# A change to a kernel

A Trainium2 kernel in Tile for eight cores. Each change is traced through the code before it is run; then its result is given, and at the end why.

## The inputs

From the reference program:

~~~python
kernel_name = 'mk_adj_resnorm_d1_adj_r2_447996'
_drawn_inputs = setup_float32
def setup_float32(seed: int=0):
    np.random.seed(seed)
    _w = jnp.asarray
    def _rec_inputs():
        import jax
        import jax.numpy as jnp
        _gk = jax.random.key(0)
        x = -0.0001538 + 1 * jax.random.normal(jax.random.fold_in(_gk, 1), (32, 256, 384), jnp.float32)
        _a = jax.random.bernoulli(jax.random.fold_in(_gk, 2), 0.03125, (32, 256, 256))
        _a = jnp.logical_or(_a, jnp.swapaxes(_a, -1, -2))
        _a = jnp.logical_or(_a, jnp.eye(256, dtype=bool))
        _af = _a.astype(jnp.float32)
        _af = _af * jax.random.uniform(jax.random.fold_in(_gk, 3), (32, 256, 256), jnp.float32, 0.05, 4.42607)
        adj = _af
        return (x, adj)
    x, adj = _rec_inputs()
    def _L0_gnn_setup():
        import jax, jax.numpy as jnp
        import numpy as np
        NUM_HEADS = 12
        HIDDEN = 384
        HEAD = HIDDEN // NUM_HEADS
        SCALE = HIDDEN ** (-0.5)
        key = jax.random.key(0)
        ks = jax.random.split(key, 8)
        B, N = (16, 256)
        std = HIDDEN ** (-0.5)
        return {'x': jax.random.normal(ks[0], (B, N, HIDDEN), dtype=jnp.float32), 'encoding_bias': jax.random.normal(ks[1], (B, N, N), dtype=jnp.float32), 'Wq': jax.random.normal(ks[2], (HIDDEN, HIDDEN), dtype=jnp.float32) * std, 'Wk': jax.random.normal(ks[3], (HIDDEN, HIDDEN), dtype=jnp.float32) * std, 'Wv': jax.random.normal(ks[4], (HIDDEN, HIDDEN), dtype=jnp.float32) * std, 'bv': jax.random.normal(ks[5], (HIDDEN,), dtype=jnp.float32) * 0.01, 'Wo': jax.random.normal(ks[6], (HIDDEN, HIDDEN), dtype=jnp.float32) * std, 'bo': jax.random.normal(ks[7], (HIDDEN,), dtype=jnp.float32) * 0.01}
    _L0_gnn_all = _L0_gnn_setup()
    _L0_gnn_in = {k: v for k, v in _L0_gnn_all.items() if k in ('Wq', 'Wk', 'Wv', 'bv', 'Wo', 'bo')}
    del _L0_gnn_all
    return {'x': x, 'adj': adj, 'L0_gnn_Wq': _L0_gnn_in['Wq'], 'L0_gnn_Wk': _L0_gnn_in['Wk'], 'L0_gnn_Wv': _L0_gnn_in['Wv'], 'L0_gnn_bv': _L0_gnn_in['bv'], 'L0_gnn_Wo': _L0_gnn_in['Wo'], 'L0_gnn_bo': _L0_gnn_in['bo']}
def setup_float32(seed=0):
    import zlib
    import numpy as np
    out = dict(_drawn_inputs(seed))
    spreads = {}
    factors = {'L0_gnn_bv': 5.199, 'L0_gnn_bo': 5.737}
    for name, (base, spread) in spreads.items():
        noise = np.random.default_rng([zlib.crc32(name.encode()), seed]).standard_normal(out[name].shape)
        drawn = base * np.exp(spread * noise) if base else spread * noise
        out[name] = jnp.asarray(drawn.astype(out[name].dtype))
    for name, factor in factors.items():
        out[name] = (out[name] * factor).astype(out[name].dtype)
    return out
def setup_inputs():
    return {k: jnp.asarray(v).astype(jnp.bfloat16) for k, v in setup_float32(0).items()}
~~~

## The kernel

This version passes the check below.

~~~python
import concourse.bass as bass
from concourse import mybir
from concourse.libnrt import (
    PhysicalAddress,
    get_dma_mask_from_physical,
    logical_to_physical_core_id,
)
from concourse.masks import make_identity
BF16 = mybir.dt.bfloat16
F32 = mybir.dt.float32
ALU = mybir.AluOpType
AF = mybir.ActivationFunctionType
ENG = mybir.EngineType
N_CORES = 8
B, N, H = 32, 256, 384
WARM = 5
HEADS, HD = 12, 32
VW = HD + 2
E_HI, R_LO, R_HI = 1e13, 1e-30, 1e15
BPC = B // N_CORES
SCALE = H ** -0.5
EPS = 1e-5
def input_shard_spec():
    return {}
def bcast(ap, shape):
    return ap.broadcast_to(shape)
def kernel(tc, ins, outs):
    nc = tc.nc
    x, adj, out = ins["x"], ins["adj"], outs[0]
    w_in = {k: ins["L0_gnn_W" + k] for k in "qkvo"}
    with (
        tc.sbuf_pool(name="const", bufs=1) as const,
        tc.sbuf_pool(name="work", bufs=3) as work,
        tc.sbuf_pool(name="small", bufs=4) as small,
        tc.psum_pool(name="ps_s", bufs=1) as ps_s,
        tc.psum_pool(name="ps_o", bufs=1) as ps_o,
        tc.psum_pool(name="ps_m", bufs=3) as ps_m,
    ):
        ident = const.tile([128, 128], BF16, name="ident")
        make_identity(nc, ident[:])
        zero = const.tile([128, 512], BF16, name="zero")
        nc.vector.memset(zero[:], 0.0)
        mhalf = const.tile([128, 2], F32, name="mhalf")
        nc.gpsimd.memset(mhalf[:], -0.5)
        xa = const.tile([128, BPC, 2, H], BF16, name="xa")
        xs = [xa[:, b] for b in range(BPC)]
        xb = [const.tile([128, 2, H], BF16, name=f"xb{b}") for b in range(BPC)]
        adja = const.tile([128, BPC, 2, N], BF16, name="adja")
        adjs = [adja[:, b] for b in range(BPC)]
        recs = const.tile([128, BPC * 3, 8, 2], F32, name="recs")
        esum = const.tile([128, 2 * BPC], F32, name="esum")
        ajunk = const.tile([128, 2 * N], BF16, name="ajunk")
        okall = const.tile([128, N_CORES], F32, name="okall")
        okme = okall[:, 0:1]
        ones = const.tile([128, 1], F32, name="ones")
        nc.gpsimd.memset(okall[:], 1.0)
        nc.gpsimd.memset(ones[:], 1.0)
        wa = {k: const.tile([128, 3, H], BF16, name=f"w{k}") for k in "qkvo"}
        bvb = const.tile([128, H], BF16, name="bvb")
        bob = const.tile([128, H], BF16, name="bob")
        def load_w(eng, k, lo, hi):
            eng.dma_start(
                out=wa[k][:, lo:hi], in_=w_in[k][lo * 128 : hi * 128, :].rearrange("(o p) i -> p o i", p=128)
            )
        def load_x(eng, rank, lo, hi):
            eng.dma_start(
                out=xa[:, lo:hi],
                in_=x[rank * BPC + lo : rank * BPC + hi].rearrange("b (p t) h -> p b (t h)", t=2),
            )
        def load_adj(eng, rank, lo, hi):
            eng.dma_start(
                out=adja[:, lo:hi],
                in_=adj[rank * BPC + lo : rank * BPC + hi].rearrange("b (p t) m -> p b (t m)", t=2),
            )
        nc.gpsimd.dma_start(out=bvb[:], in_=ins["L0_gnn_bv"][:].unsqueeze(0).broadcast_to([128, H]))
        nc.gpsimd.dma_start(out=bob[:], in_=ins["L0_gnn_bo"][:].unsqueeze(0).broadcast_to([128, H]))
        for arm in tc.SwitchCoreId([ENG.SP, ENG.Activation], n=128):
            rank = arm.logical % 8
            load_x(nc.sync, rank, 0, 1)
            load_w(nc.scalar, "q", 0, 1)
            load_w(nc.sync, "k", 0, 1)
            load_adj(nc.scalar, rank, 0, 1)
            load_w(nc.sync, "q", 1, 3)
            load_w(nc.sync, "k", 1, 3)
            load_w(nc.sync, "v", 0, 3)
            load_x(nc.sync, rank, 1, 2)
            load_adj(nc.sync, rank, 1, 2)
            load_w(nc.sync, "o", 0, 3)
            load_x(nc.sync, rank, 2, BPC)
            load_adj(nc.sync, rank, 2, BPC)
        v1 = [const.tile([128, 2, HEADS, VW], BF16, name=f"v1{b}") for b in range(BPC)]
        for b in range(BPC):
            nc.gpsimd.memset(v1[b][:, 0, :, HD:VW], 1.0)
            nc.gpsimd.memset(v1[b][:, 1, :, HD : HD + 1], 1.0)
            nc.gpsimd.memset(v1[b][:, 1, :, HD + 1 : VW], 0.0)
        xT = [const.tile([128, 3, N], BF16, name=f"xT{b}") for b in range(BPC)]
        wT = const.tile([128, 4, 3, H], BF16, name="wT")
        E = [const.tile([128, 2 * N], BF16, name=f"E{b}") for b in range(BPC)]
        qk = {(b, g): const.tile([128, 2, N], BF16, name=f"qk{b}{g}") for b in range(BPC) for g in range(3)}
        rounds = [(b, [t]) for b in range(BPC) for t in range(2)]
        every = [const.tile([128, N_CORES, len(ts) * H], BF16, name=f"every{r}") for r, (b, ts) in enumerate(rounds)]
        wslot = {k: i for i, k in enumerate("qkvo")}
        def transpose_w(parts):
            pt = ps_m.tile([128, len(parts), 3, 128], BF16, name="pm")
            for i, (k, o) in enumerate(parts):
                for ic in range(3):
                    nc.tensor.transpose(pt[:, i, ic, :], wa[k][:, o, ic * 128 : (ic + 1) * 128], ident[:])
            def evacuate(copies):
                for i, (k, o) in enumerate(parts):
                    copies[i % len(copies)](out=wT[:, wslot[k], :, o * 128 : (o + 1) * 128], in_=pt[:, i])
            return evacuate
        def transpose_x(b):
            pt = ps_m.tile([128, 3, N], BF16, name="pm")
            for ic in range(3):
                for t in range(2):
                    nc.tensor.transpose(
                        pt[:, ic, t * 128 : (t + 1) * 128], xs[b][:, t, ic * 128 : (ic + 1) * 128], ident[:]
                    )
            return lambda copy: copy(out=xT[b][:], in_=pt[:])
        def adj_exp(b):
            pt = ps_m.tile([128, 2, 2, 128], BF16, name="pm")
            for s in range(2):
                for t in range(2):
                    nc.tensor.transpose(
                        pt[:, s, t, :],
                        adjs[b][:, t, :].rearrange("p (m s) -> p s m", s=2)[:, s, :],
                        ident[:],
                    )
            return lambda: nc.scalar.activation(
                out=E[b][:],
                in_=pt[:].rearrange("p a b c -> p (a b c)"),
                func=AF.Exp,
                accum_out=esum[:, b : b + 1],
            )
        def project_qk(b, g):
            pq = ps_m.tile([128, 2, N], F32, name="pm")
            for i in range(2):
                for ic in range(3):
                    nc.tensor.matmul(
                        pq[:, i, :],
                        lhsT=wT[:, i, ic, g * 128 : (g + 1) * 128],
                        rhs=xT[b][:, ic, :],
                        start=ic == 0,
                        stop=ic == 2,
                    )
            return lambda copy: copy(out=qk[b, g][:], in_=pq[:])
        def project_v(b, s):
            pv = ps_m.tile([128, H], F32, name="pm")
            for ic in range(3):
                nc.tensor.matmul(
                    pv[:],
                    lhsT=xT[b][:, ic, s * 128 : (s + 1) * 128],
                    rhs=wT[:, 2, ic, :],
                    start=ic == 0,
                    stop=ic == 2,
                )
            return lambda: nc.vector.tensor_tensor(
                out=v1[b][:, s, :, 0:HD],
                in0=pv[:].rearrange("p (h d) -> p h d", d=HD),
                in1=bvb[:].rearrange("p (h d) -> p h d", d=HD),
                op=ALU.add,
            )
        def scores(b, g):
            ss = [ps_s.tile([128, 2, 2, N], F32, name=f"s_ps{hp}") for hp in range(2)]
            for s in range(2):
                for j in range(4):
                    r = slice(32 * j, 32 * j + 32)
                    nc.tensor.matmul(
                        ss[j // 2][:, j % 2, s, :],
                        lhsT=qk[b, g][r, 1, s * 128 : (s + 1) * 128],
                        rhs=qk[b, g][r, 0, :],
                        start=True,
                        stop=True,
                        tile_position=(32 * j, 0),
                    )
            return ss
        def new_pair(name):
            return [work.tile([128, 2, 2, N], BF16, name=name, bufs=6) for _ in range(2)]
        def exponent(ss, p_sb, hp, n):
            nc.scalar.activation(
                out=p_sb[hp][:].rearrange("p a b c -> p (a b) c")[:, :, n],
                in_=ss[hp][:].rearrange("p a b c -> p (a b) c")[:, :, n],
                func=AF.Exp,
                scale=SCALE,
            )
        def weigh(b, p_sb, p_w, hp, n, eng=None):
            weights = E[b][:].rearrange("p (b c) -> p b c", b=2)[:, :, n].unsqueeze(1)
            (eng or nc.vector).tensor_tensor(
                out=p_w[hp][:, :, :, n],
                in0=p_sb[hp][:, :, :, n],
                in1=weights.broadcast_to([128, 2, 2, n.stop - n.start]),
                op=ALU.mult,
            )
        def attend(b, g, pws, ts, bank=None):
            if bank is None:
                bank = ps_o.tile([128, 512], F32, name="po")[:]
            po = bank[:, 0 : 8 * VW].rearrange("p (a b) -> p a b", b=VW)
            for j in range(4):
                for t in ts:
                    for s in range(2):
                        nc.tensor.matmul(
                            po[:, t * 4 + j, :],
                            lhsT=pws[j // 2][:, j % 2, s, t * 128 : (t + 1) * 128],
                            rhs=v1[b][:, s, g * 4 + j, :],
                            start=s == 0,
                            stop=s == 1,
                        )
            on = work.tile([128, 8, HD], BF16, name="on", bufs=3)
            r = slice(4 * ts[0], 4 * ts[-1] + 4)
            rec = recs[:, b * 3 + g, r]
            nc.vector.reciprocal(out=rec, in_=po[:, r, HD:VW])
            def normalize():
                nc.vector.tensor_tensor(
                    out=on[:, r],
                    in0=po[:, r, 0:HD],
                    in1=rec[:, :, 0:1].broadcast_to([128, 4 * len(ts), HD]),
                    op=ALU.mult,
                )
            return bank, on, normalize
        def transpose_o(b, g, bank, on, ts):
            pt = bank[:, 384:512].bitcast(BF16).rearrange("p (t n) -> p t n", t=2)
            for t in ts:
                nc.tensor.transpose(pt[:, t, :], on[:, 4 * t : 4 * t + 4, :].rearrange("p h d -> p (h d)"), ident[:])
            tt = slice(ts[0], ts[-1] + 1)
            return lambda copy: copy(out=oTs[b][:, tt, g, :], in_=pt[:, tt])
        def project_out(b, t, py, parts):
            for c in parts:
                if c < 0:
                    nc.tensor.matmul(py[:], lhsT=ident[:], rhs=xb[b][:, t, :], start=True, stop=False)
                else:
                    nc.tensor.matmul(
                        py[:], lhsT=oTs[b][:, t, c, :], rhs=wT[:, 3, c, :], start=False, stop=c == 2
                    )
        def new_bank():
            return ps_m.tile([128, 512], F32, name="pm")[:]
        def new_out():
            return ps_m.tile([128, H], F32, name="pm")
        def statistics(py):
            st = small.tile([128, 6], F32, name="st")
            nc.vector.bn_stats(out=st[:], in_=py[:])
            return st
        def moments(st, shift=False):
            mv = small.tile([128, 2], F32, name="mv")
            nc.vector.bn_aggr(out=mv[:], in_=st[:])
            veps = small.tile([128, 1], F32, name="veps")
            rstd = small.tile([128, 1], F32, name="rstd")
            nc.gpsimd.tensor_scalar(veps[:], mv[:, 1:2], EPS, None, ALU.add)
            nc.gpsimd.tensor_tensor(out=rstd[:], in0=veps[:], in1=mhalf[:, 0:1], op=ALU.pow)
            if not shift:
                return mv, rstd
            nmr = small.tile([128, 1], F32, name="nmr")
            nc.gpsimd.tensor_scalar(nmr[:], mv[:, 0:1], rstd[:], -1.0, ALU.mult, ALU.mult)
            return mv, rstd, nmr
        def copy_out(py):
            ysb = work.tile([128, H], F32, name="ysb", bufs=4)
            nc.scalar.copy(out=ysb[:], in_=py[:])
            return ysb
        def layer_norm(st, ysb, res, t):
            mv, rstd = moments(st)
            nc.gpsimd.tensor_scalar(res[:, t, :], ysb[:], mv[:, 0:1], rstd[:], ALU.subtract, ALU.mult)
        for b in range(BPC):
            nc.gpsimd.tensor_tensor(
                out=xb[b][:], in0=xs[b][:], in1=bob[:].unsqueeze(1).broadcast_to([128, 2, H]), op=ALU.add
            )
        ress = [const.tile([128, 2, H], BF16, name=f"res{b}") for b in range(BPC)]
        oTs = [const.tile([128, 2, 3, 128], BF16, name=f"oT{b}") for b in range(BPC)]
        def exchange(cc, sem):
            b, ts = rounds[sem]
            cols = slice(ts[0] * H, (ts[-1] + 1) * H)
            tt = slice(ts[0], ts[-1] + 1)
            nc.sync.dma_start(out=out[b].rearrange("(p t) h -> p t h", t=2)[:, tt, :], in_=ress[b][:, tt, :])
            for arm in tc.SwitchCoreId([ENG.Pool, ENG.SP], n=128):
                rank = arm.logical % 8
                dst = logical_to_physical_core_id(arm.logical - rank, arm.node_id_4, trn_type="TRN2")
                if rank:
                    pa = PhysicalAddress.from_phys(dst)
                    cc.remote_dma(
                        every[sem][:, rank, :],
                        ress[b][:].rearrange("p t h -> p (t h)")[:, cols],
                        remote_sem=cc.sems[sem],
                        pid=pa.pnc,
                        routing_id=pa.rid,
                        dma_engine_mask=get_dma_mask_from_physical(arm.pa.phys, dst),
                    )
                else:
                    cc.wait_entry_barrier(synchronizes=[every[sem][:]])
                    inc = 0
                    for r in range(1, 8):
                        peer = logical_to_physical_core_id(arm.logical + r, arm.node_id_4, trn_type="TRN2")
                        inc += bin(get_dma_mask_from_physical(peer, dst)).count("1")
                    cc.wait_inc(cc.sems[sem], inc, acquire=[every[sem][:]])
                    nc.sync.dma_start(
                        out=out[:, :, :].rearrange("(r b) (p t) h -> p r b (t h)", b=BPC, t=2)[:, 1:, b, cols],
                        in_=every[sem][:, 1:, :],
                    )
        def check_adj(b):
            nc.scalar.activation(
                out=ajunk[:],
                in_=adjs[b].rearrange("p t m -> p (t m)"),
                func=AF.Exp,
                scale=-1.0,
                accum_out=esum[:, BPC + b : BPC + b + 1],
            )
        def check_rows():
            r, rh = (recs[:, :, :, i] for i in range(2))
            shape = [128, BPC * 3, 8]
            ge, ok, half, pad = (small.tile(shape, F32, name=n, bufs=1) for n in ("ge", "ok", "half", "pad"))
            okr = small.tile([128, 1], F32, name="okr", bufs=1)
            etop = small.tile([128, 1], F32, name="etop", bufs=1)
            nc.vector.tensor_scalar(ge[:], r, R_LO, None, ALU.is_ge)
            nc.vector.tensor_scalar(half[:], rh, 1.0 / 128, None, ALU.is_equal)
            nc.vector.scalar_tensor_tensor(ok[:], r, R_HI, ge[:], ALU.is_le, ALU.mult)
            nc.vector.scalar_tensor_tensor(pad[:], r, 1.0 / 256, half[:], ALU.is_equal, ALU.mult)
            nc.vector.tensor_reduce(out=etop[:], in_=esum[:], axis=mybir.AxisListType.X, op=ALU.max)
            nc.vector.tensor_tensor(out=ok[:], in0=ok[:], in1=pad[:], op=ALU.subtract)
            nc.vector.tensor_reduce(out=okr[:], in_=ok[:], axis=mybir.AxisListType.XY, op=ALU.min)
            nc.vector.scalar_tensor_tensor(okme, etop[:], E_HI, okr[:], ALU.is_le, ALU.mult)
        def exchange_ok(cc):
            for arm in tc.SwitchCoreId([ENG.Pool], n=128):
                rank = arm.logical % 8
                dst = logical_to_physical_core_id(arm.logical - rank, arm.node_id_4, trn_type="TRN2")
                if rank:
                    pa = PhysicalAddress.from_phys(dst)
                    cc.remote_dma(
                        okall[:, rank : rank + 1],
                        okme,
                        remote_sem=cc.sems[len(rounds)],
                        pid=pa.pnc,
                        routing_id=pa.rid,
                        dma_engine_mask=get_dma_mask_from_physical(arm.pa.phys, dst),
                    )
                else:
                    inc = 0
                    for r in range(1, 8):
                        peer = logical_to_physical_core_id(arm.logical + r, arm.node_id_4, trn_type="TRN2")
                        inc += bin(get_dma_mask_from_physical(peer, dst)).count("1")
                    cc.wait_inc(cc.sems[len(rounds)], inc, acquire=[okall[:]])
        def recompute(i):
            xi = work.tile([128, 2, H], BF16, name="f_x", bufs=1)
            ai = work.tile([128, 2, N], BF16, name="f_a", bufs=1)
            nc.sync.dma_start(out=xi[:], in_=x[bass.ds(i, 1)].rearrange("o (p t) h -> p (o t) h", t=2))
            nc.sync.dma_start(out=ai[:], in_=adj[bass.ds(i, 1)].rearrange("o (p t) m -> p (o t) m", t=2))
            xbi = work.tile([128, 2, H], BF16, name="f_xb", bufs=1)
            nc.gpsimd.tensor_tensor(
                out=xbi[:], in0=xi[:], in1=bob[:].unsqueeze(1).broadcast_to([128, 2, H]), op=ALU.add
            )
            xTi = work.tile([128, 3, N], BF16, name="f_xT", bufs=1)
            pt = ps_m.tile([128, 3, N], BF16, name="pm")
            for ic in range(3):
                for t in range(2):
                    nc.tensor.transpose(
                        pt[:, ic, t * 128 : (t + 1) * 128], xi[:, t, ic * 128 : (ic + 1) * 128], ident[:]
                    )
            nc.vector.tensor_copy(out=xTi[:], in_=pt[:])
            qki = work.tile([128, 3, 2, N], BF16, name="f_qk", bufs=1)
            for g in range(3):
                pq = ps_m.tile([128, 2, N], F32, name="pm")
                for w in range(2):
                    for ic in range(3):
                        nc.tensor.matmul(
                            pq[:, w, :],
                            lhsT=wT[:, w, ic, g * 128 : (g + 1) * 128],
                            rhs=xTi[:, ic, :],
                            start=ic == 0,
                            stop=ic == 2,
                        )
                nc.scalar.copy(out=qki[:, g], in_=pq[:])
            vi = work.tile([128, 2, H], BF16, name="f_v", bufs=1)
            for s in range(2):
                pv = ps_m.tile([128, H], F32, name="pm")
                for ic in range(3):
                    nc.tensor.matmul(
                        pv[:],
                        lhsT=xTi[:, ic, s * 128 : (s + 1) * 128],
                        rhs=wT[:, 2, ic, :],
                        start=ic == 0,
                        stop=ic == 2,
                    )
                nc.vector.tensor_tensor(out=vi[:, s], in0=pv[:], in1=bvb[:], op=ALU.add)
            resi = work.tile([128, 2, H], BF16, name="f_res", bufs=1)
            for t in range(2):
                on = work.tile([128, H], BF16, name="f_on", bufs=1)
                for g in range(3):
                    sp = [ps_s.tile([128, 2, 2, N], F32, name=f"s_ps{hp}") for hp in range(2)]
                    for j in range(4):
                        nc.tensor.matmul(
                            sp[j // 2][:, j % 2, 0, :],
                            lhsT=qki[32 * j : 32 * j + 32, g, 0, t * 128 : (t + 1) * 128],
                            rhs=qki[32 * j : 32 * j + 32, g, 1, :],
                            start=True,
                            stop=True,
                            tile_position=(32 * j, 0),
                        )
                    a = work.tile([128, 4, N], F32, name="f_s", bufs=1)
                    mx, big, den, keep = (
                        small.tile([128, 4, 1], F32, name=n, bufs=1) for n in ("f_mx", "f_big", "f_den", "f_keep")
                    )
                    for hp in range(2):
                        for m in range(2):
                            nc.vector.scalar_tensor_tensor(
                                a[:, 2 * hp : 2 * hp + 2].rearrange("p j (m s) -> p j m s", s=2)[:, :, :, m],
                                sp[hp][:, :, 0, m * 128 : (m + 1) * 128],
                                SCALE,
                                ai[:, t, :]
                                .rearrange("p (m s) -> p s m", s=2)[:, m : m + 1, :]
                                .broadcast_to([128, 2, 128]),
                                ALU.mult,
                                ALU.add,
                            )
                    nc.vector.tensor_reduce(out=mx[:], in_=a[:], axis=mybir.AxisListType.X, op=ALU.max)
                    nc.vector.tensor_reduce(
                        out=big[:], in_=a[:], axis=mybir.AxisListType.X, op=ALU.max, apply_absolute_value=True
                    )
                    nc.vector.tensor_tensor(
                        out=a[:], in0=a[:], in1=mx[:].broadcast_to([128, 4, N]), op=ALU.subtract
                    )
                    nc.scalar.activation(out=a[:], in_=a[:], func=AF.Exp)
                    nc.vector.tensor_reduce(out=den[:], in_=a[:], axis=mybir.AxisListType.X, op=ALU.add)
                    nc.vector.tensor_scalar(keep[:], big[:], 0.0, None, ALU.not_equal)
                    nc.vector.reciprocal(out=den[:], in_=den[:])
                    nc.vector.tensor_tensor(out=den[:], in0=den[:], in1=keep[:], op=ALU.mult)
                    pn = work.tile([128, 4, N], BF16, name="f_p", bufs=1)
                    nc.vector.tensor_tensor(
                        out=pn[:], in0=a[:], in1=den[:].broadcast_to([128, 4, N]), op=ALU.mult
                    )
                    pp = ps_m.tile([128, 4, 2, 128], BF16, name="pm")
                    pT = work.tile([128, 4, 2, 128], BF16, name="f_pT", bufs=1)
                    for j in range(4):
                        for s in range(2):
                            nc.tensor.transpose(
                                pp[:, j, s, :], pn[:, j, :].rearrange("p (m s) -> p s m", s=2)[:, s, :], ident[:]
                            )
                    nc.vector.tensor_copy(out=pT[:], in_=pp[:])
                    oo = ps_o.tile([128, 512], F32, name="po")
                    for j in range(4):
                        h = 4 * g + j
                        for s in range(2):
                            nc.tensor.matmul(
                                oo[:, j * HD : (j + 1) * HD],
                                lhsT=pT[:, j, s, :],
                                rhs=vi[:, s, h * HD : (h + 1) * HD],
                                start=s == 0,
                                stop=s == 1,
                            )
                    nc.vector.tensor_copy(
                        out=on[:, g * 128 : (g + 1) * 128].rearrange("p (j d) -> p j d", d=HD), in_=oo[:, 0:128].rearrange("p (j d) -> p j d", d=HD)
                    )
                po = ps_m.tile([128, 3, 128], BF16, name="pm")
                oT = work.tile([128, 3, 128], BF16, name="f_oT", bufs=1)
                for c in range(3):
                    nc.tensor.transpose(po[:, c, :], on[:, c * 128 : (c + 1) * 128], ident[:])
                nc.vector.tensor_copy(out=oT[:], in_=po[:])
                py = ps_m.tile([128, H], F32, name="pm")
                nc.tensor.matmul(py[:], lhsT=ident[:], rhs=xbi[:, t, :], start=True, stop=False)
                for c in range(3):
                    nc.tensor.matmul(py[:], lhsT=oT[:, c, :], rhs=wT[:, 3, c, :], start=False, stop=c == 2)
                ysb = copy_out(py)
                layer_norm(statistics(ysb), ysb, resi, t)
            nc.sync.dma_start(out=out[bass.ds(i, 1)].rearrange("o (p t) h -> p (o t) h", t=2), in_=resi[:])
        steps = [(b, g) for b in range(BPC) for g in range(3)]
        acopy, vcopy = nc.scalar.copy, nc.vector.tensor_copy
        copies = {"a": acopy, "v": vcopy}
        full, halves = slice(0, N), [slice(0, 128), slice(128, N)]
        plan = (
            "X0 Wq0 Wk0 x0 wq0:a wk0:v Q0 q0:a J0 j0 Wq1k1 wq1k1:v S0 E0 Q1 q1:v Wq2k2 wq2k2:v Wv0v1 Wv2"
            " M0.0 wv0v1:v wv2:a M0.1"
            " S1 E1 Q2 q2:a K0 X1 V0.0 V0.1 x1 v0.0 v0.1 M1.0 M1.1"
            " S2 E2 Q3 q3:a A0 n0 J1 j1 K1 V1.0 O0 M2.0 o0 M2.1 v1.0 Q4 q4:a"
            " S3 E3 A1 n1 V1.1 M3.0 X2 O1 o1 v1.1 M3.1 x2 Q5 q5:a"
            " S4 E4 A2 B3 n2 n3 Q6 q6:a Wo0o1 M4.0 O2 O3 o2 o3 M4.1 wo0o1:av"
            " S5 E5 K2 Wo2 J2 A4 wo2:v n4 Y0.0 y0.0 j2 M5.0 V2.0 O4 o4 M5.1 s0.0 Q7 q7:a"
            " S6 E6 A5 g0.0 n5 Z0 v2.0 V2.1 Y0.1 y0.1 K3 M6.0 O5 o5 v2.1 M6.1 s0.1 Q8 q8:a"
            " S7 E7 A6 g0.1 n6 Z1 X3 Y1.0 y1.0 x3:v M7.0 J3 O6 o6 M7.1 j3 s1.0 Q9 q9:a"
            " S8 E8 A7 g1.0 n7 Z2 Y1.1 y1.1 M8.0 V3.0 O7 o7 M8.1 s1.1 Q10 q10:a"
            " S9 E9 A8 g1.1 n8 Z3 v3.0 V3.1 Q11 M9.0 q11:a O8 o8 v3.1 M9.1"
            " S10 E10 Y2.0 s2.0 A9 t2.0 n9 M10.0 S11 F0 O9 M10.1 o9 F1 Y2.1 s2.1 a2.0 Z4 N0 A10 t2.1 n10 G0.0 B0 m0 N1"
            " G0.1 O10 o10:a U0 u0:a a2.1 Z5 G1.0 B1 m1 C0 G1.1 h0 U1 u1:a i0 C1 h1 i1 D"
        )
        def run(cc, plan):
            ss, psb, pws, on, ev, py = {}, {}, {}, {}, {}, {}
            for token in plan.split():
                op, arg = token[0], token[1:]
                key, _, how = arg.partition(":")
                if op == "S":
                    ss[int(arg)] = scores(*steps[int(arg)])
                elif op == "E":
                    i = int(arg)
                    psb[i], pws[i] = new_pair("p_sb"), new_pair("p_w")
                    for hp in range(2):
                        exponent(ss[i], psb[i], hp, full)
                elif op == "M":
                    i, hp = (int(v) for v in arg.split("."))
                    weigh(steps[i][0], psb[i], pws[i], hp, full)
                elif op == "F":
                    i = len(steps) - 1
                    if arg == "0":
                        psb[i], pws[i] = new_pair("p_sb"), new_pair("p_w")
                    for hp in range(2):
                        exponent(ss[i], psb[i], hp, halves[int(arg)])
                elif op == "N":
                    i = len(steps) - 1
                    for hp in range(2):
                        eng = nc.gpsimd if (arg, hp) == ("1", 0) else nc.vector
                        weigh(steps[i][0], psb[i], pws[i], hp, halves[int(arg)], eng)
                elif op == "A":
                    i = int(arg)
                    *on[i], ev["n" + arg] = attend(*steps[i], pws[i], [0, 1])
                elif op == "O":
                    i = int(arg)
                    ev["o" + arg] = transpose_o(*steps[i], *on[i], [0, 1])
                elif op in "oux":
                    ev[op + key](copies[how or "v"])
                elif op == "W":
                    ev["w" + arg] = transpose_w([(arg[k], int(arg[k + 1])) for k in range(0, len(arg), 2)])
                elif op == "w":
                    ev[op + key]([copies[c] for c in how])
                elif op == "Q":
                    ev["q" + arg] = project_qk(*steps[int(arg)])
                elif op == "q":
                    ev[op + key](copies[how])
                elif op == "X":
                    ev["x" + arg] = transpose_x(int(arg))
                elif op == "J":
                    ev["j" + arg] = adj_exp(int(arg))
                elif op == "V":
                    ev["v" + arg] = project_v(*(int(v) for v in arg.split(".")))
                elif op == "Y":
                    b, t = (int(v) for v in arg.split("."))
                    py[arg] = new_out()
                    project_out(b, t, py[arg], (-1, 0, 1, 2))
                elif op == "y":
                    b, t = (int(v) for v in arg.split("."))
                    py[arg] = copy_out(py[arg])
                elif op == "s":
                    ev["s" + arg] = statistics(py[arg])
                elif op == "g":
                    b, t = (int(v) for v in arg.split("."))
                    layer_norm(ev["s" + arg], py[arg], ress[b], t)
                elif op == "Z":
                    exchange(cc, int(arg))
                elif op == "G":
                    b = BPC - 1
                    c, t = (int(v) for v in arg.split("."))
                    if c == 0:
                        py[t] = new_out()[:] if t == 0 else ps_s.tile(
                            [128, 2, 2, N], F32, name="s_ps1"
                        )[:, 0].rearrange("p a b -> p (a b)")[:, 0:H]
                    project_out(b, t, py[t], (1,) if c else (-1, 0))
                elif token == "B3":
                    *on[3], ev["n3"] = attend(*steps[3], pws[3], [0, 1], new_bank())
                elif op == "B":
                    i, t = len(steps) - 1, int(arg)
                    if t == 0:
                        banks = ps_s.tile([128, 2, 2, N], F32, name="s_ps0")
                        bank = banks[:, 0].rearrange("p a b -> p (a b)")
                    else:
                        bank = None
                    *on[t - 2], ev["m" + arg] = attend(*steps[i], pws[i], [t], bank)
                elif op == "U":
                    t = int(arg)
                    ev["u" + arg] = transpose_o(*steps[-1], *on[t - 2], [t])
                elif op == "C":
                    project_out(BPC - 1, int(arg), py[int(arg)], (2,))
                elif op == "K":
                    check_adj(int(arg))
                elif op == "t":
                    ev["t" + arg] = moments(ev["s" + arg], shift=True)
                elif op == "a":
                    b, t = (int(v) for v in arg.split("."))
                    rstd, shift = ev["t" + arg][1:]
                    nc.scalar.activation(
                        out=ress[b][:, t, :], in_=py[arg][:], func=AF.Identity, scale=rstd[:], bias=shift[:]
                    )
                elif op == "h":
                    ev["h" + arg] = statistics(py[int(arg)])
                elif op == "i":
                    ev["i" + arg] = moments(ev["h" + arg])
                elif op == "D":
                    b = BPC - 1
                    for t in range(2):
                        mv, rstd = ev[f"i{t}"]
                        nc.vector.tensor_scalar(
                            ress[b][:, t, :], py[t][:], mv[:, 0:1], rstd[:], ALU.subtract, ALU.mult
                        )
                        exchange(cc, len(rounds) - 2 + t)
                else:
                    ev[token]()
        with (
            tc.collective(
                replica_groups=[list(range(8))], shared_outs=[e[:] for e in every] + [okall[:]], sems=len(rounds) + 1
            ) as cc,
            tc.manual_schedule(engines={ENG.PE, ENG.DVE, ENG.Activation, ENG.SP}),
        ):
            warm = ps_s.tile([128, 2, 2, N], F32, name="s_ps1")
            for _ in range(WARM):
                nc.tensor.matmul(warm[:, 0], lhsT=zero[:, 0:128], rhs=zero[:], start=True, stop=True)
            run(cc, plan)
            check_rows()
            exchange_ok(cc)
        bad = small.tile([128, N_CORES], F32, name="bad", bufs=1)
        badp = small.tile([128, 1], F32, name="badp", bufs=1)
        badi = small.tile([1, 1], mybir.dt.int32, name="badi", bufs=1)
        nc.vector.tensor_scalar(bad[:], okall[:], 1.0, 0.0, ALU.not_equal, ALU.add, accum_out=badp[:])
        pb = ps_m.tile([1, 1], F32, name="pm")
        nc.tensor.matmul(pb[:], lhsT=badp[:], rhs=ones[:], start=True, stop=True)
        nc.vector.tensor_copy(out=badi[:], in_=pb[:])
        count = nc.values_load(badi[:], min_val=0, max_val=128 * N_CORES)
        with tc.If(count > 0):
            with tc.For_i(0, B) as i:
                recompute(i)
~~~

## The check

Each version is built for the chip and then run in the instruction-level simulator with its race detector on. The run must end, and the outputs must be finite and agree with the reference within bounds. A version can fail by a data race, a semaphore race, a deadlock, NaN or inf, wrong values, a read of memory that it has not written, or a refusal by the build. The simulator fills memory that was never written with NaN and refuses most reads of bytes that still belong to an earlier tile. Tile gives a tile its slot at its first write; tiles of one tag take their slots in the order in which the code first writes them, while other ready work may be reordered; a deadlock over slots is found when the kernel is built.

## Change 1, to the kernel above

~~~diff
--- before.py
+++ after.py
@@ -473,8 +473,8 @@
             " S7 E7 A6 g0.1 n6 Z1 X3 Y1.0 y1.0 x3:v M7.0 J3 O6 o6 M7.1 j3 s1.0 Q9 q9:a"
             " S8 E8 A7 g1.0 n7 Z2 Y1.1 y1.1 M8.0 V3.0 O7 o7 M8.1 s1.1 Q10 q10:a"
             " S9 E9 A8 g1.1 n8 Z3 v3.0 V3.1 Q11 M9.0 q11:a O8 o8 v3.1 M9.1"
-            " S10 E10 Y2.0 s2.0 A9 t2.0 n9 M10.0 S11 F0 O9 M10.1 o9 F1 Y2.1 s2.1 a2.0 Z4 N0 A10 t2.1 n10 G0.0 B0 m0 N1"
-            " G0.1 O10 o10:a U0 u0:a a2.1 Z5 G1.0 B1 m1 C0 G1.1 h0 U1 u1:a i0 C1 h1 i1 D"
+            " S10 E10 Y2.0 s2.0 A9 t2.0 n9 M10.0 S11 F0 O9 M10.1 o9 F1 Y2.1 s2.1 a2.0 Z4 N0 N1 A10 t2.1 n10 G0.0 B0 m0"
+            " B1 m1 G0.1 O10 o10:a U0 u0:a a2.1 Z5 U1 u1:a G1.0 C0 G1.1 C1 h0 i0 h1 i1 D"
         )
         def run(cc, plan):
             ss, psb, pws, on, ev, py = {}, {}, {}, {}, {}, {}
@@ -552,9 +552,7 @@
                     i, t = len(steps) - 1, int(arg)
                     if t == 0:
                         banks = ps_s.tile([128, 2, 2, N], F32, name="s_ps0")
-                        bank = banks[:, 0].rearrange("p a b -> p (a b)")
-                    else:
-                        bank = None
+                    bank = banks[:, t].rearrange("p a b -> p (a b)")
                     *on[t - 2], ev["m" + arg] = attend(*steps[i], pws[i], [t], bank)
                 elif op == "U":
                     t = int(arg)
~~~

### Trace

1. The diff, hunk by hunk.
 - Plan line S10: `N1` moves from after `m0` to just after `N0`. It touches step 11's p_w tiles, columns 128:256.
 - Plan tail: `B1 m1` moves before `G0.1 O10`. `U1 u1:a` moves before `G1.0`. `C1` moves before `h0 i0`. These touch tags "on", "s_ps0", "pm", `oTs[3]` and py[0], py[1].
 - The B branch: `bank = banks[:, t]...` is now used for t=1 as well, so B1 leaves tag "po" for the second half of the s_ps0 tile.

2. Is N1 early enough to lack an input? `F0` creates `psb[11], pws[11]`, and `F1` exponentiates `halves[1]` for both hp; it stands before `s2.1` in the plan. N1 reads p_sb columns 128:256, which F1 wrote, and `E[3]`, which j3 wrote. The hp=0 part is on gpsimd, with SBUF operands only, so it is legal there. p_w has 6 slots and two tiles per step, so step 11 takes step 8's slots, last read by A8. That is earlier on PE. Closed.

3. Does `banks[:, 1]` name a legal, whole bank? The tile is [128, 2, 2, 256] F32: 4096 bytes per partition, two banks. `banks[:, t]` is 512 fp32, exactly one 2 KiB bank. `8 * VW` = 272 columns, and the transposes use 384:512, so both fit. B0 binds `banks` in the same call of `run` before B1 reads it. PSUM totals stay at 4 + 1 + 3 = 8 banks.

4. Is the s_ps0 slot free? Its prior tile is S11's, last read by `exponent` hp 0 in F0 and F1, which precede B0 on ACT with no wait on B0. B1 allocates no PSUM tile and uses only the second half. That bank held S11 scores, whose readers are the same exponents, so the same release covers it.

5. Does B1 read or leave unwritten columns? With ts=[1], matmuls write `po[:, 4+j, :]`, j=0..3: columns 136 to 271. `r = slice(4, 8)`, so the reciprocal reads `po[:, 4:8, HD:VW]` and normalize `po[:, 4:8, 0:HD]`, all written. `transpose_o` with ts=[1] writes and copies only `pt[:, 1]`. Closed by the `tt` slice.

6. Can start flags damage a group? The Trainium skill's PSUM page says a `first_mm` clears bits over the whole bank in the written quadrants. In B1 each j runs s=0 with start and s=1 at once, so no group is open across another start in bank 1. B0 is complete in bank 0 before B1. py[0] is in a pm bank and py[1] in s_ps1's first bank; G0, G1 and C accumulate there with start only at c=-1. No B, O or U writes those banks. Closed.

7. Does an engine meet another in one bank? While m0 has DVE reading bank 0, B1's PE writes go to bank 1. U0 writes bank 0 only after m0, since it reads the `on` that m0 wrote. U1 writes bank 1 after m1 likewise, while u0's ACT read is in bank 0. Same-bank pairs within the tile are ordered by Tile's tracking.

8. Does tag "on" deadlock with 3 slots? First writes run n8, n9, n10, m0, m1. m0 needs n8's slot, read by O8; m1 needs n9's, read by O9. Both transposes precede B0 on PE. n10's tile waits for O10, but nothing before O10 needs its slot. Closed.

9. Could the fixed queues cycle? PE: A10, G0.0, B0, B1, G0.1, O10, U0, U1, G1.0, C0, G1.1, C1. DVE: N0, N1's hp 1, A10's reciprocal, bn_aggr, n10, then B0's and B1's parts, later h0, i0, h1, i1, D. ACT: F1, a2.0, o10, u0, a2.1, u1. B1 waits for Pool's N1 half, which waits only for F1. a2.1 waits for t2.1, whose DVE part is earlier. G0.0's pm tile follows those of V3.1, Q11, Y2.0 and Y2.1 on three slots, and v3.1 and q11, which release the first two, both stand earlier. Every wait points to an earlier token.

10. Could Pool's rank-0 waits block N1? Z4 already stood before N1, and peers' round-4 sends need a2.0, not rank 0's N1. Z5 needs a2.1, after u0, hence after B1 and N1, so it cannot be made ready ahead of N1.

11. Are the output operands ready? G1 reads `oTs[3][:, t, 1]` after o10; C0 reads slot 2 after u0 and C1 after u1. h0 follows C0, h1 follows C1, and D follows both moments. The `st` and `mv` tags have 4 buffers, with their DVE order unchanged.

12. Nothing found survives. The riskiest new access is B1's write to the second bank of s_ps0, closed by F1's exponents preceding it and by the bank-sized `banks[:, t]`. The forecast is a pass with the same arithmetic.

Verdict before the run: it passes the check (chance of passing: 92 in 100).

### Result

The version passed the check.

## Why change 1 passed

A near version deadlocked:

~~~text
concourse.bass_interp.DeadlockException: Deadlock detected!
Tile po_3389 (needed by I-3390, InstMatmult from kernel.py::201) is waiting for a slot of tag 'po' (without tag= or offset=, a tile's tag is its name) of pool 'ps_o' (bufs=1); all of that tag's slots are held by po_3346.
If the tiles on a line above must be live at the same time, raise bufs= for their tag or give some of them another tag.
Core 0, ins I-3391, InstMatmult from kernel.py::201 deadlocked waiting for instruction I-3390, InstMatmult from kernel.py::201 to start in instruction I-3391
[cut]
~~~

From that version to this one:

~~~diff
--- before.py
+++ after.py
@@ -553,7 +553,5 @@
                     if t == 0:
                         banks = ps_s.tile([128, 2, 2, N], F32, name="s_ps0")
-                        bank = banks[:, 0].rearrange("p a b -> p (a b)")
-                    else:
-                        bank = None
+                    bank = banks[:, t].rearrange("p a b -> p (a b)")
                     *on[t - 2], ev["m" + arg] = attend(*steps[i], pws[i], [t], bank)
                 elif op == "U":
~~~

The place that could break is the move of `B1` ahead of `O10`. `A10` takes the one slot of tag `po` (`ps_o`, `bufs=1`). That tile stays live until `transpose_o` writes into the same bank and `o10:a` copies it out, because `pt = bank[:, 384:512]...`. PE is under `tc.manual_schedule`, so it runs the plan's order: `A10 ... G0.0 B0 m0 B1 m1 G0.1 O10`.

With the old `bank = None` for t=1, `attend` asks for a new `po` tile at `B1`. Its slot needs `O10`, which stands behind `B1` on PE. The near version's message shows the blocked request of this cycle: `po_3389`, needed by I-3390, waits for the slot held by `po_3346` (`A10`'s, since the code requests no other `po` tile between `A10` and `B1`), and I-3391 waits behind I-3390.

`bank = banks[:, t]...` removes the request. `B1` uses the second 2 KiB bank of the `s_ps0` tile that `B0` already holds, whose previous readers `F0` and `F1` come earlier.

In the starting kernel the `bank = None` branch was safe because `O10 o10:a` preceded `B1`.

The deciding rule comes from the code and the message: the next tile of a one-slot tag cannot be first written ahead of a use of its holder in the same fixed queue.

On a chip. No chip run of this version is shown, and a pass in the simulator leaves that open.

The trace in hindsight. The forecast was right, but the decisive point was only half reached. Step 1 saw that "B1 leaves tag "po"", and steps 3 and 4 showed the new bank legal and free. No step said that `po` is still held by `A10` until `O10` and `o10`, which now follow `B1`; step 12 names the bank write as the riskiest access instead.

Step 9 is false in "which waits only for F1": `weigh` also reads `E[3]` from `j3` and needs the `p_w` slot last read by `A8`, as step 2 had it. Both are earlier, so the conclusion stands.

Step 10 asks about "Pool's rank-0 waits", but, `cc.wait_entry_barrier` apart, there is none for the arrivals: `cc.wait_inc` as called here puts no wait on Pool: it only declares the coming count, and the `nc.sync` DMA that reads `every[sem]` is what waits for it. That N1 is not blocked still holds.

The pass settles the queue-order and slot doubts in the build and the simulator. No step rested on left-out lines.

To carry over. When a reordering moves an accumulation ahead of the transpose that finishes with an earlier tile of a single-slot PSUM tag, check whether the moved step still requests that tag or has a bank already free.
